# A change to a kernel

A Trainium2 kernel in raw Bass for eight cores. Each change is traced through the code before it is run; then its result is given, and at the end why.

## The inputs

From the reference program:

~~~python
kernel_name = 'mk_seq_postln_d1_jaxref_4096_177d2c'
~~~

The reference program's inputs, by name, type and shape, before any split over the cores:

~~~text
L0_attn_hidden_states: float32 [8, 2048, 4096]
L0_attn_in_proj_w: float32 [10304, 4096]
L0_attn_conv_weight: float32 [6144, 4]
L0_attn_conv_bias: float32 [6144]
L0_attn_dt_bias: float32 [64]
L0_attn_A_log: float32 [64]
L0_attn_D: float32 [64]
L0_attn_norm_weight: float32 [4096]
L0_attn_out_proj_w: float32 [4096, 4096]
L0_ffn_W_up: float32 [4096, 4096]
L0_ffn_gate_w: float32 [4, 4096]
L0_ffn_expert_bias: float32 [4]
L0_ffn_lora_A: float32 [4, 8, 4096]
L0_ffn_lora_B: float32 [4, 4096, 8]
~~~

## The kernel

This version passes the check below. Parts that the changes do not touch are left out, as marked.

~~~python
import contextlib
import numpy as np
import concourse.bass as bass
import concourse.mybir as mybir
from concourse.bass_utils import run_bass_kernel_spmd
F32 = mybir.dt.float32
BF16 = mybir.dt.bfloat16
AF = mybir.ActivationFunctionType
ALU = mybir.AluOpType
AX = mybir.AxisListType
O_BIG = 0
O_W = 131072
O_PH = 147456
O_HL = O_PH
O_TAB = O_PH + 4096
O_HBC = O_PH + 8192
O_XBC = O_PH + 14464
O_STATE = O_PH + 20608
O_SBF = O_PH + 22656
O_DTXS = O_PH + 24704
O_XTM = O_PH + 26752
O_YN = O_PH + 29312
O_YTMP = O_PH + 31360
O_YXD = O_PH + 35456
O_DM = O_PH + 39552
O_MW = O_PH + 43648
O_SCM = O_PH + 45696
O_SCG = O_PH + 49792
O_CACC = O_PH + 50304
O_EVAC = O_PH + 52352
O_STM = O_PH + 56448
O_C = O_PH + 58880
ARENA_F32 = 53184
class Steps:
    def __init__(self, sem, names):
        self.sem, self.names = sem, names.split()
    def at(self, n, name):
        return n * len(self.names) + self.names.index(name) + 1
    def all(self, n):
        return n * len(self.names)
class Seq:
    def __init__(self, sem):
        self.sem, self.n = sem, 0
    def inc(self, inst):
        inst.then_inc(self.sem, 1)
        self.n += 1
def build_mamba(L=2048):
    DM, II, CONV = 4096, 4096, 6144
    NCH = L // 128
    NBG = L // 256
    HP = L + 32
    GW = 8 * NCH
    TT = 512
    NT = L // TT
    nc = bass.Bass("TRN2", target_bir_lowering=False)
    stack = contextlib.ExitStack()
    def din(name, r, c):
        return nc.dram_tensor(name, [r, c], F32, kind="ExternalInput").ap().tensor
    def dint(name, r, c, dt):
        return nc.dram_tensor(name, [r, c], dt, kind="Internal").ap().tensor
# ... lines 61 to 84 left out
    out_fm = nc.dram_tensor("out_fm", [DM, L], F32, kind="ExternalOutput").ap().tensor
    def rows(t, w, r0, nr, c0, ncol):
        return bass.AP(t, r0 * w + c0, [[w, nr], [1, ncol]])
    ar32 = stack.enter_context(nc.sbuf_tensor("AR", [128, ARENA_F32], F32))
    ar16 = ar32.bitcast(BF16)
    PS = [stack.enter_context(nc.psum_tensor(f"PS{i}", [128, 512], F32)) for i in range(7)]
    PT = stack.enter_context(nc.psum_tensor("PT", [128, 512], F32))
    PB = PT.bitcast(BF16)
    PSA, PSB, PSC, PSD, PSE, PSF, PSG = PS
    def f32v(byte, n, p0=0, np_=128):
        return ar32[p0:p0 + np_, byte // 4:byte // 4 + n]
    def bfv(byte, n, p0=0, np_=128):
        return ar16[p0:p0 + np_, byte // 2:byte // 2 + n]
    def f32ap(byte, dims):
        return bass.AP(ar32, byte // 4, [[ARENA_F32, 128]] + dims)
    def bfap(byte, dims):
        return bass.AP(ar16, byte // 2, [[2 * ARENA_F32, 128]] + dims)
# ... lines 102 to 108 left out
    O_EB = O_C + 2368
# ... lines 110 to 117 left out
    O_NEGA, O_DTB, O_DREP = O_C + 3776, O_C + 4032, O_C + 4288
# ... lines 119 to 121 left out
    def xsl(tt, dc):
        return bfv(O_BIG + tt * 32768 + dc * 1024, 512)
    wbf = [bfv(O_W, 4096), bfv(O_W + 8192, 4096)]
    evac = [bfv(O_EVAC + 1024 * i, 512) for i in range(4)]
    O_T = [O_XBC + 4096 * i for i in range(8)]
# ... lines 127 to 132 left out
    def heads_rep(byte):
        return f32ap(byte, [[8, 8], [0, NCH], [1, 8]])
    def hl(c):
        return bfv(O_HL + c * 256, 128)
    def head_col(byte, h):
        return bass.AP(ar16, byte // 2 + h, [[2 * ARENA_F32, 128], [0, 128]])
    def tab_col(q, c, h):
        return f32v(O_TAB + (h // 8 % 2) * 16 * GW + (q * GW + c * 8 + h % 8) * 4, 1)
    def tab_rep(q, c, g):
        return f32ap(O_TAB + (g % 2) * 16 * GW + (q * GW + c * 8) * 4, [[1, 8], [0, 64]])
    def d_rep(g):
        return f32ap(O_DREP + g * 32, [[1, 8], [0, 64]])
    def hbcs(kb, cc, k, n=256):
        return bfv(O_HBC + kb % 2 * 3120 + (cc * 260 + k) * 2, n)
    def xbc(kb, cc, t0, n):
        return bfv(O_XBC + kb % 2 * 3072 + (cc * 256 + t0) * 2, n)
    state = f32v(O_STATE, 512)
    stm = f32v(O_STM, 512)
    sbf = [bfv(O_SBF + 1024 * i, 512) for i in range(2)]
    dtxs = [bfv(O_DTXS + 1024 * i, 512) for i in range(2)]
    xbtm = [bfv(O_XTM + 1280 * i, 640) for i in range(2)]
    xtm = [bfv(O_XTM + 1280 * i, 512) for i in range(2)]
    btm = [bfv(O_XTM + 1280 * i + 1024, 128) for i in range(2)]
    yn = [bfv(O_YN + 1024 * i, 512) for i in range(2)]
    ytmp = [f32v(O_YTMP + 2048 * i, 512) for i in range(2)]
    yxd = [f32v(O_YXD + 2048 * i, 512) for i in range(2)]
    dm_w = [f32v(O_DM + 2048 * i, 512) for i in range(2)]
    m_w = [bfv(O_MW + 1024 * i, 512) for i in range(2)]
    scm = [bfv(O_SCM + i * 256, 128) for i in range(16)]
    scg = [bfv(O_SCG + 256 * i, 128) for i in range(2)]
    cacc = [f32v(O_CACC + 1024 * i, 256) for i in range(2)]
    def ysl(tt, ic):
        return bfv(O_BIG + tt * 32768 + ic * 1024, 512)
    def zsl(oc):
        return f32v(O_BIG + oc * 2048, 512)
    o = O_PH
    xs = [f32v(o + 2048 * i, 512) for i in range(3)]
    rr = [f32v(o + 6144 + 2048 * i, 512) for i in range(3)]
    sq = [f32v(o + 12288 + 2048 * i, 512) for i in range(2)]
    acc1 = [f32v(o + 16384 + 2048 * i, 512) for i in range(2)]
    acc2 = [f32v(o + 20480 + 2048 * i, 512) for i in range(2)]
    mean = [f32v(o + 24576 + 2048 * i, 512) for i in range(2)]
    rstd = [f32v(o + 28672 + 2048 * i, 512) for i in range(2)]
    O_LR = o + 32768
    lr = [f32v(O_LR + 2048 * i, 512) for i in range(4)]
    gtile = [bfv(O_LR + 1024 * i, 512) for i in range(4)]
    ytile = [bfv(O_LR + 4096 + 1024 * i, 512) for i in range(4)]
    zb = bfv(O_LR + 8192, 512, 32, 32)
    O_LG = O_LR + 9216
    ohb = bfv(O_LG + 96, 16)
    bstT = bfv(O_LR + 9472, 4096, 32, 32)
    lgT = f32v(O_LR + 9472, 512, 0, 4)
    ohT = bfv(O_LR + 9472 + 2048, 512, 0, 4)
    zm = bfv(O_LR + 17664, 2048, 32, 32)
    O_AG = O_LR + 21760
    ag = bfv(O_AG, 2048)
    def sem(name):
        return stack.enter_context(nc.semaphore(name))
    d_cst, d_nw, d_cw, d_cb, d_zero = sem("d_cst"), sem("d_nw"), sem("d_cw"), sem("d_cb"), sem("d_zero")
    d_row = [sem(f"d_row{i}") for i in range(4)]
    d_x = [sem(f"d_x{i}") for i in range(NT)]
    d_wdt, d_tst = sem("d_wdt"), sem("d_tst")
    d_w = [sem(f"d_w{i}") for i in range(2)]
    d_ev = [sem(f"d_ev{i}") for i in range(4)]
    d_tab = [sem(f"d_tab{i}") for i in range(2)]
    d_hb = [sem(f"d_hb{i}") for i in range(2)]
    d_yn = [sem(f"d_yn{i}") for i in range(2)]
    d_gt = [sem(f"d_gt{i}") for i in range(4)]
    d_yt = [sem(f"d_yt{i}") for i in range(4)]
    d_pc, d_ag, d_bst = sem("d_pc"), sem("d_ag"), sem("d_bst")
    d_w2 = [sem(f"d_w2{i}") for i in range(2)]
    d_xs = [sem(f"d_xs{i}") for i in range(3)]
    d_rs = [sem(f"d_rs{i}") for i in range(3)]
    d_lr = [sem(f"d_lr{i}") for i in range(4)]
    d_lo = [sem(f"d_lo{i}") for i in range(4)]
    v_cst, p_cst, a_cst, g_cst = sem("v_cst"), sem("p_cst"), sem("a_cst"), sem("g_cst")
    p_mm, v_ev = sem("p_mm"), sem("v_ev")
    p_dt, a_dt = sem("p_dt"), sem("a_dt")
    VB = Steps(sem("v_tab"), "x one dtp a L S d ca")
    AB = Steps(sem("a_tab"), "abs exp ln eL eS ed")
    p_tab, p_lfm, v_hl, v_a2 = sem("p_tab"), sem("p_lfm"), sem("v_hl"), sem("v_a2")
    a_tap, v_conv, a_conv = sem("a_tap"), sem("v_conv"), sem("a_conv")
    PA = Steps(sem("p_a"), "tr m0 m1")
    VA = Steps(sem("v_a"), "min0 min1 scg scm0 scm1")
    AA = Steps(sem("a_a"), "xtm e0 e1")
    GA = Steps(sem("g_a"), "sbf dtxs")
    PY = Steps(sem("p_y"), "inter intra upd")
    VY = Steps(sem("v_y"), "eL y st")
    AY = Steps(sem("a_y"), "sq ln exp yr")
    GY = Steps(sem("g_y"), "xd stm yxd")
    v_seq = Seq(sem("v_seq"))
    VS_free = sem("v_ones")
    a_gt, v_gt = sem("a_gt"), sem("v_gt")
    p_g, v_r, v_acc, a_sq, g_acc = sem("p_g"), sem("v_r"), sem("v_acc"), sem("a_sq"), sem("g_acc")
    p_st, a_std = sem("p_st"), sem("a_std")
    VS = Steps(sem("v_st"), "mean sq var eps rstd")
    v_sub, g_h, v_h, a_h, g_ag = sem("v_sub"), sem("g_h"), sem("v_h"), sem("a_h"), sem("g_ag")
    PH = Steps(sem("p_head"), "z lgT ohT sel")
    VH = Steps(sem("v_head"), "lg zb lgt max oh ohT zm")
    NU = NCH * 8
    NKB = NBG * 8
    tiles = []
    gates = iter(range(32))
    for g in range(8):
        tiles += [("h", 32 + g), ("h", 40 + g)] + [("h", g * 4 + k) for k in range(4)]
        if g > 0:
            tiles += [("g", next(gates)) for _ in range(3 + (g == 7))]
    tiles += [("g", ic) for ic in gates]
    order = [(i, it) for it in range(NT) for i in (0, 1)] + [(i, it) for i in range(2, 80) for it in range(NT)]
    NM = len(order)
# ... lines 243 to 246 left out
    def ev_count(s, m):
        return (m - s) // 4 + 1
    t_first = 4.0 * (hbc_done[0] + 1)
    t_unit = [t_first + 14 + (4.0 * NM - t_first - 20) / NU * u for u in range(NU)]
# ... lines 251 to 259 left out
    for u, t in enumerate(t_unit):
# ... lines 261 to 265 left out
        if kb + 1 < NKB:
            steps += [(t + 3 + 1.0 * k, 1, ("conv", (kb + 1) * 6 + u % 2 * 3 + k)) for k in range(3)]
        if u % 2 == 0 and kb + 2 < NKB:
            steps.append((t + 0.5, 1, ("hb", kb + 2)))
        if c == 2 and g < 7:
            steps.append((t, 1, ("tab", g + 1)))
    steps = [x for _, _, x in sorted(steps, key=lambda x: x[:2])]
    HT = NT // 2
    group = []
    for mat, tts in ((0, range(HT)), (0, range(HT, NT)), (1, range(HT))) + tuple(
            (1, (tt,)) for tt in range(HT, NT)):
        for oc in range(32):
            for tt in tts:
                group.append((mat, oc, tt))
    NG = len(group)
    first = {}
    last_of = {}
    tile_of = []
    for G, (mat, oc, tt) in enumerate(group):
        t = (mat, oc, G // (32 * HT) if G < 96 * HT else 3 + (G - 96 * HT) // 32)
        n = first.setdefault(t, (len(first), G))[0]
        last_of[n] = G
        tile_of.append(n)
    first = {n: G for n, G in first.values()}
    NTILE = len(first)
    end_of = {(mat, tt): G for G, (mat, oc, tt) in enumerate(group) if oc == 31}
    stat_at = {(mat, tt): min(G + 1, NG - 1) for (mat, tt), G in end_of.items()}
    jobs_at = {G: [] for G in range(NG)}
    tail_jobs = []
    G, room = 0, 0.0
    for j in range(64 * NT):
        k, tt = j // (32 * NT), j // 32 % NT
        if k == 1 and tt == NT - 1:
            tail_jobs.append(j)
            continue
        if G < stat_at[k, tt] + 2:
            G, room = stat_at[k, tt] + 2, 0.0
        step = 0.8 if k == 0 else 0.5
        room += step
        jobs_at[G].append(j)
        if room >= 1.0:
            room -= 1.0
            G += 1
    done_at = {j: G for G in jobs_at for j in jobs_at[G]}
    head_at = {done_at[32 * tt + 31] + 3: tt for tt in range(NT)}
    def job(j):
        return j // (32 * NT), j // 32 % NT, j % 32
    block = stack.enter_context(nc.Block())
    def sync_prog(e):
        e.dma_start(cst, rows(cst_in, 512, 0, 128, 0, 512)).then_inc(d_cst, 16)
        for i, (t, n) in enumerate(csrc):
            e.dma_start(crow[i], rows(t, n, 0, 1, 0, n)).then_inc(d_row[i], 16)
        e.dma_start(nw_s, rows(nw_in, 32, 0, 128, 0, 32)).then_inc(d_nw, 16)
        e.dma_start(cw_s, rows(cw_in, 192, 0, 128, 0, 192)).then_inc(d_cw, 16)
        e.dma_start(cb_s, rows(cb_in, 48, 0, 128, 0, 48)).then_inc(d_cb, 16)
        e.wait_ge(g_cst, 1)
        e.dma_start(bass.AP(hbc_sp, 28, [[HP, 128], [128 * HP, 48], [1, 4]]),
                    bfap(O_HBC, [[4, 48], [1, 4]])).then_inc(d_zero, 16)
        for kind, *n in steps:
            if kind == "ev":
                m, = n
                i, it = order[m]
                k, t = tiles[i]
                e.wait_ge(v_ev, m + 1)
                dst = rows(hbc_sp, HP, t * 128, 128, 32 + it * TT, TT) if k == "h" else rows(
                    gate_sp, L, t * 128, 128, it * TT, TT)
                e.dma_start(dst, evac[m % 4]).then_inc(d_ev[m % 4], 16)
            elif kind == "T1":
                e.wait_ge(VB.sem, VB.at(0, "ca"))
                e.wait_ge(AB.sem, AB.at(0, "ed"))
                for q, t in enumerate((t_dtp, t_eL, t_eS, t_s1)):
                    e.dma_start(rows(tab_sp, 8 * GW, q * 128, 128, 0, 8 * GW), t).then_inc(d_tst, 16)
            elif kind == "tab":
                g, = n
                if g == 0:
                    e.wait_ge(d_tst, 64)
                elif g >= 2:
                    e.wait_ge(VY.sem, VY.at((g - 1) * NCH - 1, "st"))
                    e.wait_ge(GY.sem, GY.at((g - 1) * NCH - 1, "stm"))
                e.dma_start(f32ap(O_TAB + g % 2 * 16 * GW, [[GW, 4], [1, GW]]),
                            bass.AP(tab_sp, g * GW, [[8 * GW, 128], [128 * 8 * GW, 4], [1, GW]])).then_inc(
                                d_tab[g % 2], 16)
            elif kind == "hb":
                kb, = n
                g, t0 = kb // NBG, kb % NBG * 256 + 29
# ... lines 351 to 360 left out
                e.dma_start(bfap(O_HBC + kb % 2 * 3120 + 4 * 520, [[260, 2], [1, 259]]),
                            bass.AP(hbc_sp, (32 + g) * 128 * HP + t0, [[HP, 128], [1024 * HP, 2], [1, 259]])).then_inc(
                                d_hb[kb % 2], 16)
            elif kind == "yn":
                u, = n
                g, c = u // NCH, u % NCH
                e.wait_ge(AY.sem, AY.at(u, "yr"))
                e.dma_start(rows(yn_sp, II, c * 128, 128, g * 512, 512), yn[u % 2]).then_inc(d_yn[u % 2], 16)
        e.wait_ge(GY.sem, GY.all(NU))
        e.wait_ge(VY.sem, VY.all(NU))
# ... lines 371 to 378 left out
        def load_w(n):
            mat, oc, tt = group[first[n]]
            if n >= 2:
                e.wait_ge(p_g, last_of[n - 2] + 1)
            e.dma_start(wbf[n % 2], rows((wo_bf, wu_bf)[mat], DM, oc * 128, 128, 0, DM)).then_inc(d_w2[n % 2], 16)
        def load_gate(n):
            tt, ic = n // 32, n % 32
            s4 = n % 4
            if n >= 4:
                e.wait_ge(v_gt, n - 3)
            e.dma_start(gtile[s4], rows(gate_sp, L, ic * 128, 128, tt * TT, TT)).then_inc(d_gt[s4], 16)
            e.dma_start(ytile[s4], rows(yn_sp, II, tt * TT, TT, ic * 128, 128), transpose=True).then_inc(d_yt[s4], 16)
        def load_res(G):
            mat, oc, tt = group[G]
            if G >= 3:
                e.wait_ge(v_r, G - 2)
            if mat == 1:
                j = tt * 32 + oc
                e.wait_ge(d_lo[j % 4], 16 * (j // 4 + 1))
            e.dma_start(xs[G % 3], rows((xt, h1f_sp)[mat], L, oc * 128, 128, tt * TT, TT)).then_inc(d_xs[G % 3], 16)
        def load_ln(j):
            k, tt, ic = job(j)
            if j >= 4:
                e.wait_ge(d_lo[j % 4], 16 * (j // 4))
                if k == 0 or j < 32 * NT + 4:
                    e.wait_ge(a_h, min(j - 3, 32 * NT))
            else:
                e.wait_ge(v_gt, 32 * NT)
            G = gidx[k, ic, tt]
            e.wait_ge(d_rs[G % 3], 16 * (G // 3 + 1))
            e.dma_start(lr[j % 4], rows((r_sp, z_sp)[k], L, ic * 128, 128, tt * TT, TT)).then_inc(d_lr[j % 4], 16)
        gidx = {g: G for G, g in enumerate((m, o_, t) for m, o_, t in group)}
        load_w(0)
        for n in range(4):
            load_gate(n)
        load_w(1)
        for n in range(4, 32 * HT):
            load_gate(n)
        load_res(0)
        load_res(1)
        ngate = 32 * HT
        for G in range(NG):
            n = tile_of[G]
            if first[n] == G and 1 <= n < NTILE - 1:
                load_w(n + 1)
            if G + 2 < NG:
                load_res(G + 2)
            if ngate < 32 * NT:
                load_gate(ngate)
                ngate += 1
            if G + 1 < NG:
                for j in jobs_at[G + 1]:
                    load_ln(j)
        for s in range(4):
            e.wait_ge(d_lo[s], 16 * 16 * NT)
    def pe_prog(e):
        e.wait_ge(v_cst, 1)
        e.wait_ge(a_cst, 1)
        for i in range(4):
            e.wait_ge(d_row[i], 16)
            e.wait_ge(v_cst, 7 + i)
            n = csrc[i][1]
            e.matmul(PSG[0:128, 0:n], onesrow, crow[i], start=True, stop=True).then_inc(p_cst, 1)
        e.wait_ge(v_cst, 11)
        e.wait_ge(d_wdt, 16)
        for kind, *n in steps:
            if kind == "mm":
                m, r = n
                i, it = order[m]
                if r == 0:
                    if i == 0:
                        e.wait_ge(d_x[it], 16 * 32)
                        if it > 0:
# ... lines 452 to 462 left out
                for dc in range(8 * r, 8 * r + 8):
                    mm = e.matmul(ps[0:128, 0:TT], wbf[i % 2][:, dc * 128:(dc + 1) * 128], xsl(it, dc),
                                  start=(dc == 0), stop=(dc == 31))
                if r == 3:
                    mm.then_inc(p_mm, 1)
            elif kind == "T1":
                e.wait_ge(VB.sem, VB.at(0, "a"))
                e.wait_ge(a_dt, NT)
# ... lines 471 to 473 left out
                mm.then_inc(p_tab, 1)
            elif kind == "F":
                k, = n
                e.wait_ge(v_a2, k + 1)
# ... lines 478 to 480 left out
                mm.then_inc(p_lfm, 1)
            elif kind == "A":
                u, = n
                g, c = u // NCH, u % NCH
# ... lines 485 to 527 left out
        for G, (mat, oc, tt) in enumerate(group):
# ... lines 529 to 546 left out
            for mat_s, tt_s in stat_at:
                if stat_at[mat_s, tt_s] == G:
                    n = mat_s * NT + tt_s
                    e.wait_ge(v_acc, end_of[mat_s, tt_s] + 1)
                    e.wait_ge(g_acc, end_of[mat_s, tt_s] + 1)
                    if n > 0:
                        e.wait_ge(VS.sem, VS.at(n - 1, "var"))
                    e.matmul(PSE[0:128, 0:TT], ones128, acc1[tt_s % 2], start=True, stop=True)
                    e.matmul(PSF[0:128, 0:TT], ones128, acc2[tt_s % 2], start=True, stop=True).then_inc(p_st, 1)
            if G in head_at:
                t = head_at[G]
# ... lines 558 to 576 left out
            if G - 3 in head_at:
                t = head_at[G - 3]
                e.wait_ge(VH.sem, VH.at(t, "ohT"))
                e.matmul(PSG[32:64, 0:TT], selTb, ohT, start=True, stop=True).then_inc(PH.sem, 1)
    def act_prog(e):
        e.wait_ge(d_row[0], 16)
        e.activation(crow[0], crow[0], AF.Exp).then_inc(a_cst, 1)
        def tap(n):
            kb, cc = n // 6, n % 6
            g = kb // NBG
            t = g * 4 + cc if cc < 4 else (32, 40)[cc - 4] + g
            if cc == 0:
                e.wait_ge(d_hb[kb % 2], 32 * (kb // 2 + 1))
            if n >= 2:
                e.wait_ge(a_conv, n - 1)
            e.activation(cacc[n % 2], hbcs(kb, cc, 0), AF.Identity, scale=cw_s[:, t * 4:t * 4 + 1],
                         bias=cb_s[:, t:t + 1]).then_inc(a_tap, 1)
        for kind, *n in steps:
# ... lines 595 to 608 left out
                e.wait_ge(VB.sem, VB.at(0, "L"))
# ... lines 610 to 614 left out
            elif kind == "conv":
                n, = n
                if n == 0:
# ... lines 618 to 620 left out
                    e.wait_ge(g_cst, 2)
                if n % 6 == 0 and n >= 12:
                    e.wait_ge(PY.sem, PY.at(2 * (n // 6) - 3, "inter"))
                if n == 0 or n >= 6 and n % 3 == 0:
                    tap(n)
                if n < 5 or n >= 6 and n % 3 < 2:
                    tap(n + 1)
                e.wait_ge(v_conv, n + 1)
                e.activation(xbc(n // 6, n % 6, 0, 256), cacc[n % 2], AF.Silu).then_inc(a_conv, 1)
            elif kind == "A":
                u, = n
                r = u % 2
# ... lines 633 to 637 left out
                e.copy(xbtm[r], PB[:, 0:640]).then_inc(AA.sem, 1)
            elif kind == "B":
                u, = n
                for jb in range(2):
# ... lines 642 to 644 left out
                    e.activation(m_w[jb], dm_w[jb], AF.Exp).then_inc(AA.sem, 1)
            elif kind == "R":
                u, = n
                r = u % 2
# ... lines 649 to 653 left out
                e.activation(gcol2[r], gcol[r], AF.Ln, scale=1.0 / 512, bias=epsc).then_inc(AY.sem, 1)
                e.wait_ge(AY.sem, AY.at(u, "ln"))
                e.activation(gcol2[r], gcol2[r], AF.Exp, scale=-0.5).then_inc(AY.sem, 1)
                e.wait_ge(AY.sem, AY.at(u, "exp"))
                if u >= 2:
                    e.wait_ge(d_yn[r], 16 * (u // 2))
                e.activation(yn[r], yxd[r], AF.Identity, scale=gcol2[r]).then_inc(AY.sem, 1)
        def silu_gate(n):
            e.wait_ge(d_gt[n % 4], 16 * (n // 4 + 1))
            e.activation(gtile[n % 4], gtile[n % 4], AF.Silu).then_inc(a_gt, 1)
        def deviation(mat, tt):
            n = mat * NT + tt
            e.wait_ge(VS.sem, VS.at(n, "eps"))
            e.activation(rstd[n % 2], rstd[n % 2], AF.Sqrt).then_inc(a_std, 1)
        for n in range(32 * HT):
            silu_gate(n)
        ngate = 32 * HT
        for G, (mat, oc, tt) in enumerate(group):
            r = zsl(oc) if (mat, tt) == (1, NT - 1) else rr[G % 3]
            e.wait_ge(v_r, G + 1)
            if G >= 2:
                e.wait_ge(g_acc, G - 1)
            e.activation(sq[G % 2], r, AF.Square).then_inc(a_sq, 1)
            if (mat, tt) != (1, NT - 1):
                e.dma_start(rows((r_sp, z_sp)[mat], L, oc * 128, 128, tt * TT, TT), r).then_inc(d_rs[G % 3], 16)
            if ngate < 32 * NT:
                silu_gate(ngate)
                ngate += 1
            for mat_s, tt_s in stat_at:
                if stat_at[mat_s, tt_s] == G:
                    deviation(mat_s, tt_s)
            for j in jobs_at[G]:
                k, t, ic = job(j)
                e.wait_ge(g_h, j + 1)
                if k == 0:
                    e.dma_start(rows(h1f_sp, L, ic * 128, 128, t * TT, TT), lr[j % 4]).then_inc(d_lo[j % 4], 16)
                    e.activation(ysl(t, ic), lr[j % 4], AF.Copy).then_inc(a_h, 1)
                else:
                    e.dma_start(rows(out_fm, L, ic * 128, 128, t * TT, TT), lr[j % 4]).then_inc(d_lo[j % 4], 16)
        for j in tail_jobs:
            k, t, ic = job(j)
            if ic % 2 == 0:
                e.wait_ge(g_h, tail_jobs[0] + ic // 2 + 1)
            else:
                e.wait_ge(v_h, ic // 2 + 1)
            e.dma_start(rows(out_fm, L, ic * 128, 128, t * TT, TT), zsl(ic)).then_inc(d_lo[j % 4], 16)
    def dve_prog(e):
        e.wait_ge(d_cst, 16)
        e.tensor_copy(id128b, cst[:, 128:256]).then_inc(v_cst, 1)
        for p in (0, 64):
            e.tensor_copy(bfv(O_ID2, 64, p, 64), cst[p:p + 64, 128 + p:192 + p]).then_inc(v_cst, 1)
            e.tensor_scalar(bfv(O_NID2, 64, p, 64), cst[p:p + 64, 128 + p:192 + p], -1.0, None,
                            ALU.mult).then_inc(v_cst, 1)
        e.tensor_copy(selTb, selTf).then_inc(v_cst, 1)
        e.wait_ge(a_cst, 1)
        e.tensor_scalar(crow[0], crow[0], -1.0, None, ALU.mult).then_inc(v_cst, 1)
        for i in range(4):
            e.wait_ge(p_cst, i + 1)
            e.tensor_copy(crep[i], PSG[:, 0:csrc[i][1]]).then_inc(v_cst, 1)
        for kind, *n in steps:
            if kind == "ev":
                m, = n
                e.wait_ge(p_mm, m + 1)
                if m >= 4:
                    e.wait_ge(d_ev[m % 4], 16 * (m // 4))
                e.tensor_copy(evac[m % 4], (PSE, PSG)[m % 2][:, 0:TT]).then_inc(v_ev, 1)
            elif kind == "T0":
                e.wait_ge(a_dt, NT)
                e.wait_ge(v_cst, 11)
# ... lines 723 to 732 left out
                e.tensor_tensor(f32ap(O_T[4], [[GW, 8], [8, NCH], [1, 8]]), f32ap(O_T[3], [[GW, 8], [8, NCH], [1, 8]]),
                                heads_rep(O_NEGA), ALU.mult).then_inc(VB.sem, 1)
            elif kind == "T1":
                e.wait_ge(p_tab, 1)
                for t, ps in ((t_L, (PSA, PSB)), (t_S, (PSC, PSD))):
# ... lines 738 to 744 left out
                e.wait_ge(v_seq.sem, v_seq.n)
                e.tensor_tensor(t_S, t_S, t_L, ALU.subtract).then_inc(VB.sem, 1)
                e.wait_ge(AB.sem, AB.at(0, "ed"))
                e.tensor_tensor(t_s1, t_S, t_dtp, ALU.mult).then_inc(VB.sem, 1)
            elif kind == "E":
                k, = n
                if k == 0:
                    e.wait_ge(VB.sem, VB.at(0, "a"))
                else:
                    e.wait_ge(v_hl, k)
                v_seq.inc(e.tensor_copy(f32ap(O_A2, [[128, 4], [8, 8], [1, 8]]),
# ... lines 756 to 759 left out
            elif kind == "F":
# ... lines 761 to 764 left out
                e.tensor_tensor(bfv(O_HL + k * 1024, 512, 64, 64), PSF[64:128, 0:512],
                                bfv(O_HL + k * 1024, 512, 64, 64), ALU.subtract).then_inc(v_hl, 1)
            elif kind == "conv":
                n, = n
# ... lines 769 to 794 left out
            elif kind == "B" or kind == "C":
                u, = n
                g, c, r = u // NCH, u % NCH, u % 2
                if kind == "B":
                    e.wait_ge(AA.sem, AA.at(u, "xtm"))
                    if u >= 2:
                        e.wait_ge(VA.sem, VA.at(u - 2, "scm1"))
                    e.tensor_tensor(scg[r], PT[:, 320:448], triu, ALU.mult).then_inc(VA.sem, 1)
                    e.wait_ge(VA.sem, VA.at(u, "scg"))
                    if c == 0:
                        e.wait_ge(d_tab[g % 2], 16 * (g // 2 + 1))
                    if u >= 2:
                        e.wait_ge(PY.sem, PY.at(u - 2, "intra"))
                jb = 0 if kind == "B" else 1
                e.wait_ge(AA.sem, AA.at(u, f"e{jb}"))
                for j4 in range(4):
                    j = jb * 4 + j4
                    last = e.scalar_tensor_tensor(scm[r * 8 + j], scg[r], tab_col(0, c, g * 8 + j),
                                                  m_w[jb][:, j4 * 128:(j4 + 1) * 128], ALU.mult, ALU.mult)
                last.then_inc(VA.sem, 1)
            elif kind == "Z":
                u, = n
                g, c, r = u // NCH, u % NCH, u % 2
                e.wait_ge(PY.sem, PY.at(u, "inter"))
                if u >= 2:
                    e.wait_ge(AY.sem, AY.at(u - 2, "sq"))
                e.tensor_tensor(ytmp[r], PSB[:, 0:512], tab_rep(1, c, g), ALU.mult).then_inc(VY.sem, 1)
                e.wait_ge(PY.sem, PY.at(u, "intra"))
                e.wait_ge(VY.sem, VY.at(u, "eL"))
                e.tensor_tensor(ytmp[r], PSA[:, 0:512], ytmp[r], ALU.add).then_inc(VY.sem, 1)
            elif kind == "S":
                u, = n
                e.wait_ge(PY.sem, PY.at(u, "upd"))
# ... lines 828 to 834 left out
        e.wait_ge(GY.sem, GY.all(NU))
        e.tensor_scalar(ones128, ones128, 1.0 / 4096, None, ALU.mult).then_inc(VS_free, 1)
        def gate_mul(n):
            e.wait_ge(d_yt[n % 4], 16 * (n // 4 + 1))
            e.wait_ge(a_gt, n + 1)
            e.scalar_tensor_tensor(ysl(n // 32, n % 32), gtile[n % 4], nw_s[:, n % 32:n % 32 + 1], ytile[n % 4],
                                   ALU.mult, ALU.mult).then_inc(v_gt, 1)
        def statistics(mat, tt):
            n = mat * NT + tt
            m, r = mean[n % 2], rstd[n % 2]
            e.wait_ge(p_st, n + 1)
            if n >= 2:
                e.wait_ge(v_sub, 32 * (n - 1))
                e.wait_ge(g_h, 32 * (n - 1))
            e.tensor_copy(m, PSE[:, 0:TT]).then_inc(VS.sem, 1)
            e.wait_ge(VS.sem, VS.at(n, "mean"))
            e.tensor_tensor(r, m, m, ALU.mult).then_inc(VS.sem, 1)
            e.wait_ge(VS.sem, VS.at(n, "sq"))
            e.tensor_tensor(r, PSF[:, 0:TT], r, ALU.subtract).then_inc(VS.sem, 1)
            e.wait_ge(VS.sem, VS.at(n, "var"))
            e.tensor_scalar(r, r, 1e-5, None, ALU.add).then_inc(VS.sem, 1)
            e.wait_ge(a_std, n + 1)
            e.reciprocal(r, r).then_inc(VS.sem, 1)
        e.wait_ge(d_nw, 16)
        for n in range(32 * HT):
            gate_mul(n)
        ngate = 32 * HT
        for G, (mat, oc, tt) in enumerate(group):
            r = zsl(oc) if (mat, tt) == (1, NT - 1) else rr[G % 3]
            e.wait_ge(p_g, G + 1)
            e.wait_ge(d_xs[G % 3], 16 * (G // 3 + 1))
            if (mat, tt) != (1, NT - 1) and G >= 3:
                e.wait_ge(d_rs[G % 3], 16 * (G // 3))
                e.wait_ge(a_sq, G - 2)
                e.wait_ge(v_acc, G - 2)
            e.tensor_tensor(r, PS[G % 4][:, 0:TT], xs[G % 3], ALU.add).then_inc(v_r, 1)
            e.wait_ge(v_r, G + 1)
            if G > 0:
                e.wait_ge(v_acc, G)
            if oc == 0:
                n = mat * NT + tt
                if n >= 2:
                    e.wait_ge(p_st, n - 1)
                e.tensor_copy(acc1[tt % 2], r).then_inc(v_acc, 1)
            else:
                e.tensor_tensor(acc1[tt % 2], acc1[tt % 2], r, ALU.add).then_inc(v_acc, 1)
            if ngate < 32 * NT:
                gate_mul(ngate)
                ngate += 1
            for mat_s, tt_s in stat_at:
                if stat_at[mat_s, tt_s] == G:
                    statistics(mat_s, tt_s)
            for j in jobs_at[G]:
                k, t, ic = job(j)
                n = k * NT + t
                e.wait_ge(d_lr[j % 4], 16 * (j // 4 + 1))
                e.wait_ge(VS.sem, VS.at(n, "rstd"))
                e.tensor_tensor(lr[j % 4], lr[j % 4], mean[n % 2], ALU.subtract).then_inc(v_sub, 1)
            if G in head_at:
                t = head_at[G]
                e.wait_ge(PH.sem, PH.at(t, "z"))
                e.tensor_copy(lgT, PSG[0:4, 0:TT]).then_inc(VH.sem, 1)
                e.tensor_copy(zb, PSG[32:64, 0:TT]).then_inc(VH.sem, 1)
            if G - 1 in head_at:
                t = head_at[G - 1]
                e.wait_ge(PH.sem, PH.at(t, "lgT"))
                e.tensor_tensor(f32ap(O_LG, [[4, 4], [1, 4]]),
                                bass.AP(PSG, 0, [[512, 128], [4, 4], [1, 4]]),
                                f32ap(O_EB, [[0, 4], [1, 4]]), ALU.add).then_inc(VH.sem, 1)
                e.wait_ge(VH.sem, VH.at(t, "lgt"))
                e.tensor_reduce(f32v(O_LG + 64, 4), f32ap(O_LG, [[4, 4], [1, 4]]), AX.X, ALU.max).then_inc(VH.sem, 1)
                e.wait_ge(VH.sem, VH.at(t, "max"))
                e.tensor_tensor(bfap(O_LG + 96, [[4, 4], [1, 4]]), f32ap(O_LG, [[4, 4], [1, 4]]),
                                f32ap(O_LG + 64, [[1, 4], [0, 4]]), ALU.is_ge).then_inc(VH.sem, 1)
            if G - 2 in head_at:
                t = head_at[G - 2]
                e.wait_ge(PH.sem, PH.at(t, "ohT"))
                e.tensor_copy(ohT, PB[0:4, 0:TT]).then_inc(VH.sem, 1)
            if G - 3 in head_at:
                t = head_at[G - 3]
                e.wait_ge(PH.sem, PH.at(t, "sel"))
                e.tensor_tensor(zm[:, t * TT:(t + 1) * TT], PSG[32:64, 0:TT], zb, ALU.mult).then_inc(VH.sem, 1)
        n = 2 * NT - 1
        e.wait_ge(VS.sem, VS.at(n, "rstd"))
        for j in tail_jobs:
            k, t, ic = job(j)
            e.wait_ge(a_sq, end_of[1, t] - 31 + ic + 1)
            e.tensor_tensor(zsl(ic), zsl(ic), mean[n % 2], ALU.subtract).then_inc(v_sub, 1)
            if ic % 2 == 1:
                e.wait_ge(v_sub, j + 1)
                e.tensor_tensor(zsl(ic), zsl(ic), rstd[n % 2], ALU.mult).then_inc(v_h, 1)
    def pool_prog(e):
        def load_tile(i):
            k, t = tiles[i]
            e.dma_start(wbf[i % 2], rows(win_t, DM, (t + 32 * (k == "h")) * 128, 128, 0, DM)).then_inc(d_w[i % 2], 16)
        e.dma_start(bfap(O_T[0], [[64, 32], [1, 64]]),
                    bass.AP(win_t, 80 * 128 * DM, [[DM, 128], [128, 32], [1, 64]])).then_inc(d_wdt, 16)
        for it in range(NT):
            for dc in range(32):
                e.dma_start(xsl(it, dc), rows(xt, L, dc * 128, 128, it * TT, TT)).then_inc(d_x[it], 16)
            if it == 0:
                e.memset(zero, 0.0).then_inc(g_cst, 1)
                e.memset(epsc, 1e-5).then_inc(g_cst, 1)
                load_tile(0)
                load_tile(1)
        for kind, *n in steps:
            if kind == "w":
                i, = n
                e.wait_ge(p_mm, m_last[i - 2] + 1)
                load_tile(i)
                if 8 <= i < 72:
                    n = i - 8
                    e.dma_start(rows((wo_bf, wu_bf)[n // 32], DM, (n % 32) * 128, 128, 0, DM),
                                rows((wout_t, wup_t)[n // 32], DM, (n % 32) * 128, 128, 0, DM)).then_inc(d_pc, 16)
            elif kind == "A":
                u, = n
                g, c, r = u // NCH, u % NCH, u % 2
# ... lines 952 to 955 left out
                if c == 0:
                    e.memset(sbf[r], 0.0).then_inc(GA.sem, 1)
                    e.wait_ge(d_tab[g % 2], 16 * (g // 2 + 1))
                else:
                    e.wait_ge(VY.sem, VY.at(u - 1, "st"))
                    e.tensor_copy(sbf[r], state).then_inc(GA.sem, 1)
            elif kind == "B":
                u, = n
                g, c, r = u // NCH, u % NCH, u % 2
                e.wait_ge(AA.sem, AA.at(u, "xtm"))
                if u >= 2:
                    e.wait_ge(PY.sem, PY.at(u - 2, "upd"))
                e.tensor_tensor(dtxs[r], xtm[r], tab_rep(3, c, g), ALU.mult).then_inc(GA.sem, 1)
            elif kind == "X":
                u, = n
                g, c, r = u // NCH, u % NCH, u % 2
                if u >= 2:
                    e.wait_ge(AY.sem, AY.at(u - 2, "yr"))
                e.tensor_tensor(yxd[r], xtm[r], d_rep(g), ALU.mult).then_inc(GY.sem, 1)
                if u > 0:
                    e.wait_ge(VY.sem, VY.at(u - 1, "st"))
                if c == 0:
                    e.memset(stm, 0.0).then_inc(GY.sem, 1)
                else:
                    e.tensor_tensor(stm, state, tab_rep(2, c, g), ALU.mult).then_inc(GY.sem, 1)
            elif kind == "S":
                u, = n
                r = u % 2
# ... lines 984 to 992 left out
        e.memset(ag, 0.0).then_inc(g_ag, 1)
        e.dma_start(bstT, rows(loraB_st, DM, 0, 32, 0, DM)).then_inc(d_bst, 16)
        e.wait_ge(g_ag, 1)
        e.dma_start(bfap(O_AG, [[64, 32], [1, 4]]),
                    bass.AP(gwT, 0, [[4, 128], [128 * 4, 32], [1, 4]])).then_inc(d_ag, 16)
        e.dma_start(bfap(O_AG + 64, [[64, 32], [1, 32]]),
                    bass.AP(loraA_T, 0, [[32, 128], [128 * 32, 32], [1, 32]])).then_inc(d_ag, 16)
        for G, (mat, oc, tt) in enumerate(group):
            e.wait_ge(a_sq, G + 1)
            if G > 0:
                e.wait_ge(g_acc, G)
            if oc == 0:
                n = mat * NT + tt
                if n >= 2:
                    e.wait_ge(p_st, n - 1)
                e.tensor_copy(acc2[tt % 2], sq[G % 2]).then_inc(g_acc, 1)
            else:
                e.tensor_tensor(acc2[tt % 2], acc2[tt % 2], sq[G % 2], ALU.add).then_inc(g_acc, 1)
            for j in jobs_at[G]:
                k, t, ic = job(j)
                e.wait_ge(v_sub, j + 1)
                e.tensor_tensor(lr[j % 4], lr[j % 4], rstd[(k * NT + t) % 2], ALU.mult).then_inc(g_h, 1)
        for j in tail_jobs[::2]:
            k, t, ic = job(j)
            e.wait_ge(v_sub, j + 1)
            e.tensor_tensor(zsl(ic), zsl(ic), rstd[(2 * NT - 1) % 2], ALU.mult).then_inc(g_h, 1)
    block.tensor(pe_prog)
    block.vector(dve_prog)
    block.scalar(act_prog)
    block.gpsimd(pool_prog)
    block.sync(sync_prog)
    stack.close()
    return nc
def tile_w(wT, ntile):
    wT = np.asarray(wT, np.float32)
    out_dim = wT.shape[1]
    pad = ntile * 128 - out_dim
    if pad:
        wT = np.concatenate([wT, np.zeros((wT.shape[0], pad), np.float32)], axis=1)
    r = wT.reshape(32, 128, ntile, 128).transpose(2, 1, 0, 3)
    return np.ascontiguousarray(r.reshape(ntile * 128, 4096))
def make_consts():
    consts = np.zeros((128, 512), np.float32)
    ii, jj = np.arange(128)[:, None], np.arange(128)[None, :]
    consts[:, 0:128] = (ii <= jj)
    consts[:, 128:256] = np.eye(128)
    consts[0:64, 256:320] = np.eye(64)
    for e in range(4):
        consts[e, 320 + 8 * e:320 + 8 * e + 8] = 1.0
    consts[:, 352:480] = 1.0
    return consts
def kernel(**inp):
    a = {k: np.asarray(v, dtype=np.float32) for k, v in inp.items()}
    x = a["L0_attn_hidden_states"]
    B, L, DM = x.shape
# ... lines 1048 to 1068 left out
    res = run_bass_kernel_spmd(nc, in_maps, core_ids=list(range(B)))
    out = np.stack([np.ascontiguousarray(res.results[b]["out_fm"]).T for b in range(B)])
    return np.ascontiguousarray(out, dtype=np.float32)
~~~

## The check

Each version is built for the chip and then run in the instruction-level simulator with its race detector on. The run must end, and the outputs must be finite and agree with the reference within bounds. A version can fail by a data race, a semaphore race, a deadlock, NaN or inf, wrong values, a read of memory that it has not written, or a refusal by the build. The simulator fills memory that was never written with NaN and refuses most reads of bytes that still belong to an earlier tile. The race detector takes semaphore waits and drains, with what follows from them, as order. Queue order serves between TensorE's matmuls and transposes, except in the row-tile case below; on another engine it does not order a compute instruction's write after an earlier compute instruction's read, whatever the distance. It also counts as data races, when nothing orders them, two engines on one PSUM bank and 32-partition quadrant, reads included; two matmuls from different row tiles of one tiling mode into one bank and quadrant; and two Pool instructions in which different Q7 cores both read or both write the same 16 partitions, the cores being counted from each operand's start partition. A wait on an engine's compute instruction covers its earlier compute instructions. Most reads of SBUF or PSUM bytes last written under another tensor's name are refused, padding included.

## Change 1, to the kernel above

~~~diff
--- before.py
+++ after.py
@@ -163,8 +163,9 @@
     cacc = [f32v(O_CACC + 1024 * i, 256) for i in range(2)]
     def ysl(tt, ic):
         return bfv(O_BIG + tt * 32768 + ic * 1024, 512)
-    def zsl(oc):
-        return f32v(O_BIG + oc * 2048, 512)
+    def zsl(tt, oc):
+        slot = oc if tt < NT - 1 else 32 + oc if oc < 16 else oc - 16
+        return f32v(O_BIG + slot * 2048, 512)
     o = O_PH
     xs = [f32v(o + 2048 * i, 512) for i in range(3)]
     rr = [f32v(o + 6144 + 2048 * i, 512) for i in range(3)]
@@ -300,7 +301,7 @@
             continue
         if G < stat_at[k, tt] + 2:
             G, room = stat_at[k, tt] + 2, 0.0
-        step = 0.8 if k == 0 else 0.5
+        step = 0.8 if k == 0 else 2 / 3 if tt < HT else 0.5
         room += step
         jobs_at[G].append(j)
         if room >= 1.0:
@@ -310,6 +311,11 @@
     head_at = {done_at[32 * tt + 31] + 3: tt for tt in range(NT)}
     def job(j):
         return j // (32 * NT), j // 32 % NT, j % 32
+    def stays(mat, tt):
+        return mat == 1 and tt >= HT
+    def lnt(j):
+        k, tt, ic = job(j)
+        return zsl(tt, ic) if stays(k, tt) else lr[j % 4]
     block = stack.enter_context(nc.Block())
     def sync_prog(e):
         e.dma_start(cst, rows(cst_in, 512, 0, 128, 0, 512)).then_inc(d_cst, 16)
@@ -428,7 +434,8 @@
                 ngate += 1
             if G + 1 < NG:
                 for j in jobs_at[G + 1]:
-                    load_ln(j)
+                    if not stays(*job(j)[:2]):
+                        load_ln(j)
         for s in range(4):
             e.wait_ge(d_lo[s], 16 * 16 * NT)
     def pe_prog(e):
@@ -669,12 +676,12 @@
             silu_gate(n)
         ngate = 32 * HT
         for G, (mat, oc, tt) in enumerate(group):
-            r = zsl(oc) if (mat, tt) == (1, NT - 1) else rr[G % 3]
+            r = zsl(tt, oc) if stays(mat, tt) else rr[G % 3]
             e.wait_ge(v_r, G + 1)
             if G >= 2:
                 e.wait_ge(g_acc, G - 1)
             e.activation(sq[G % 2], r, AF.Square).then_inc(a_sq, 1)
-            if (mat, tt) != (1, NT - 1):
+            if not stays(mat, tt):
                 e.dma_start(rows((r_sp, z_sp)[mat], L, oc * 128, 128, tt * TT, TT), r).then_inc(d_rs[G % 3], 16)
             if ngate < 32 * NT:
                 silu_gate(ngate)
@@ -689,14 +696,14 @@
                     e.dma_start(rows(h1f_sp, L, ic * 128, 128, t * TT, TT), lr[j % 4]).then_inc(d_lo[j % 4], 16)
                     e.activation(ysl(t, ic), lr[j % 4], AF.Copy).then_inc(a_h, 1)
                 else:
-                    e.dma_start(rows(out_fm, L, ic * 128, 128, t * TT, TT), lr[j % 4]).then_inc(d_lo[j % 4], 16)
+                    e.dma_start(rows(out_fm, L, ic * 128, 128, t * TT, TT), lnt(j)).then_inc(d_lo[j % 4], 16)
         for j in tail_jobs:
             k, t, ic = job(j)
             if ic % 2 == 0:
                 e.wait_ge(g_h, tail_jobs[0] + ic // 2 + 1)
             else:
                 e.wait_ge(v_h, ic // 2 + 1)
-            e.dma_start(rows(out_fm, L, ic * 128, 128, t * TT, TT), zsl(ic)).then_inc(d_lo[j % 4], 16)
+            e.dma_start(rows(out_fm, L, ic * 128, 128, t * TT, TT), zsl(t, ic)).then_inc(d_lo[j % 4], 16)
     def dve_prog(e):
         e.wait_ge(d_cst, 16)
         e.tensor_copy(id128b, cst[:, 128:256]).then_inc(v_cst, 1)
@@ -860,10 +867,13 @@
             gate_mul(n)
         ngate = 32 * HT
         for G, (mat, oc, tt) in enumerate(group):
-            r = zsl(oc) if (mat, tt) == (1, NT - 1) else rr[G % 3]
+            r = zsl(tt, oc) if stays(mat, tt) else rr[G % 3]
             e.wait_ge(p_g, G + 1)
             e.wait_ge(d_xs[G % 3], 16 * (G // 3 + 1))
-            if (mat, tt) != (1, NT - 1) and G >= 3:
+            if (mat, tt) == (1, NT - 1) and oc >= 16:
+                j = (2 * NT - 2) * 32 + oc - 16
+                e.wait_ge(d_lo[j % 4], 16 * (j // 4 + 1))
+            elif not stays(mat, tt) and G >= 3:
                 e.wait_ge(d_rs[G % 3], 16 * (G // 3))
                 e.wait_ge(a_sq, G - 2)
                 e.wait_ge(v_acc, G - 2)
@@ -887,9 +897,12 @@
             for j in jobs_at[G]:
                 k, t, ic = job(j)
                 n = k * NT + t
-                e.wait_ge(d_lr[j % 4], 16 * (j // 4 + 1))
+                if stays(k, t):
+                    e.wait_ge(a_sq, end_of[k, t] + 1)
+                else:
+                    e.wait_ge(d_lr[j % 4], 16 * (j // 4 + 1))
                 e.wait_ge(VS.sem, VS.at(n, "rstd"))
-                e.tensor_tensor(lr[j % 4], lr[j % 4], mean[n % 2], ALU.subtract).then_inc(v_sub, 1)
+                e.tensor_tensor(lnt(j), lnt(j), mean[n % 2], ALU.subtract).then_inc(v_sub, 1)
             if G in head_at:
                 t = head_at[G]
                 e.wait_ge(PH.sem, PH.at(t, "z"))
@@ -919,10 +932,10 @@
         for j in tail_jobs:
             k, t, ic = job(j)
             e.wait_ge(a_sq, end_of[1, t] - 31 + ic + 1)
-            e.tensor_tensor(zsl(ic), zsl(ic), mean[n % 2], ALU.subtract).then_inc(v_sub, 1)
+            e.tensor_tensor(zsl(t, ic), zsl(t, ic), mean[n % 2], ALU.subtract).then_inc(v_sub, 1)
             if ic % 2 == 1:
                 e.wait_ge(v_sub, j + 1)
-                e.tensor_tensor(zsl(ic), zsl(ic), rstd[n % 2], ALU.mult).then_inc(v_h, 1)
+                e.tensor_tensor(zsl(t, ic), zsl(t, ic), rstd[n % 2], ALU.mult).then_inc(v_h, 1)
     def pool_prog(e):
         def load_tile(i):
             k, t = tiles[i]
@@ -1011,11 +1024,11 @@
             for j in jobs_at[G]:
                 k, t, ic = job(j)
                 e.wait_ge(v_sub, j + 1)
-                e.tensor_tensor(lr[j % 4], lr[j % 4], rstd[(k * NT + t) % 2], ALU.mult).then_inc(g_h, 1)
+                e.tensor_tensor(lnt(j), lnt(j), rstd[(k * NT + t) % 2], ALU.mult).then_inc(g_h, 1)
         for j in tail_jobs[::2]:
             k, t, ic = job(j)
             e.wait_ge(v_sub, j + 1)
-            e.tensor_tensor(zsl(ic), zsl(ic), rstd[(2 * NT - 1) % 2], ALU.mult).then_inc(g_h, 1)
+            e.tensor_tensor(zsl(t, ic), zsl(t, ic), rstd[(2 * NT - 1) % 2], ALU.mult).then_inc(g_h, 1)
     block.tensor(pe_prog)
     block.vector(dve_prog)
     block.scalar(act_prog)
~~~

### Trace

1. The hunks, in order, with `L=2048`, `NT=4`, `HT=2`, `TT=512`, `NG=256`.
- `zsl(tt, oc)`: f32 slots of 2048 bytes in O_BIG. tt 2 uses slots 0..31; tt 3 uses 32..47 for oc<16 and 0..15 for oc>=16.
- `step`: the pace of the k=1 jobs for tt 0 and 1 goes from 0.5 to 2/3.
- `stays`, `lnt`: mat 1 with tt 2 or 3 stays in SBUF.
- sync: `load_ln` is skipped for staying jobs (d_lr, d_lo, d_rs waits go with it).
- ACT: r comes from zsl for tt 2; no spill; the out DMA reads `lnt(j)`, incrementing d_lo.
- ACT, DVE and Pool tails: the new zsl signature.
- DVE add: a d_lo wait for tt 3, oc>=16.
- DVE job: an a_sq wait replaces d_lr; operand `lnt(j)`.
- Pool job: operand `lnt(j)`.

2. Schedule. G 0..63 is mat 0 tt 0/1, 64..127 mat 0 tt 2/3, 128..191 mat 1 tt 0/1, 192..223 mat 1 tt 2, 224..255 mat 1 tt 3. `end_of` gives (0,2)=126, (0,3)=127, (1,0)=190, (1,1)=191, (1,2)=223. The k=0 jobs of tt 2/3 start at 129 and take 64*0.8, about 51 groups, so they end near 180. The k=1 jobs start at stat_at 191+2=193. 64 jobs at 2/3 advance 42 groups with about 0.67 left over; rounding moves single jobs only. tt 2 needs G>=226, already met, so it starts at 235: job 192 at 235, 193 and 194 at 236, 195 and 196 at 237; job 192+i is at 235+ceil(i/2). Job 223 is at 251, below 256, so `jobs_at` has the key.

3. Do the new z slots overwrite a matmul operand still in use? zsl(2, oc) fills bytes 0..65535, which are ysl(0) and ysl(1). Those are read by mat 1 groups 128..191. DVE at G=192 first does `e.wait_ge(p_g, G + 1)`, and MATMULs complete in program order, so those reads are over. The heads of tt 0 and 1 fall near groups 93 and 119, earlier on PE. At G=224..239, slots 32..47 cover ysl(2); groups 192..223 are finished by p_g 225. ysl(3), at slots 48..63, is never written by zsl. These overlays are ordered.

4. Are operand reads of the staying tile ordered for tt 2? DVE writes r and increments v_r; ACT waits `v_r, G + 1` and squares. The subtract waits `a_sq, end_of[k, t] + 1` = 224, so every Square is done. It also waits for "rstd" of n=6, which follows p_st, before which PE waits `v_acc, end_of+1`; the acc1 reads are covered. Pool waits `v_sub, j + 1`, ACT's DMA waits `g_h, j + 1`. Each link closes. The operands are fp32 SBUF tiles starting at partition 0, the same kind as lr.

5. Are mean and rstd kept long enough? n=6 at G=224 waits v_sub and g_h >= 160, the jobs of n=4, which lie in groups 193 to about 214. n=7 at G=255 waits for 192, the jobs of n=5, ended by about 235. All are earlier in their queues, so neither a stale statistic nor a cycle appears.

6. Do the removed loads upset other counts? Jobs up to 191 still load with `d_lr[j % 4]`; no later job waits on d_lr. d_rs covers G up to 191 only, and no staying add waits on it. The final sync wait is 16*16*4=1024 per d_lo semaphore, the total of 64 stores each, so it is still reachable.

7. Can the new wait on d_lo hang? DVE at G=240+i waits for the store of job 192+i, placed at 235+ceil(i/2). i=0: group 235 against 240. i=7: 239 against 247. i=15: 243 against 255. ACT, Pool and DVE have passed the producing group in program order, so no cycle arises.

8. Does that wait identify its store? For G=240, j=192, the line is `e.wait_ge(d_lo[j % 4], 16 * (j // 4 + 1))`: d_lo[0] >= 784, meaning 49 stores: jobs 0, 4, ..., 192. The next stores on d_lo[0] are jobs 196 (G=237), 200 (G=239) and 204 (G=241). What keeps job 196's increments from arriving before job 192's are complete?

9. Before the change, the guard for one store per semaphore was in `load_ln`: `if j >= 4: e.wait_ge(d_lo[j % 4], 16 * (j // 4))`. The load of j came after store j-4 had landed, and store j came after that load through d_lr, v_sub and g_h. The diff skips `load_ln` for every j from 192, so that wait goes too. ACT issues store 196 after `e.wait_ge(g_h, j + 1)` alone, with v_r waits around it; Pool's g_h follows v_sub; DVE's v_sub follows a_sq and rstd. None of these depends on d_lo. DVE's d_lo waits begin only at G=240, after groups 237 and 239.

10. Might the shared ACT queue order the completions? The Trainium skill's DMA page says that completion is not FIFO per issuing engine, and that two DMAs in flight on one semaphore let a threshold pass on the later one's early engine increments. So 784 can be met with increments of 196 or 200 standing in for missing ones of 192. Even store 188 (tt 1) need not have landed when 192 is issued, since no load 192 waits for it.

11. A middle trip: G=244, j=196, threshold 800; job 200 (G=239) and job 204 (G=241) are already issuable. The last trip: G=255, j=207, d_lo[3] >= 832; jobs 211, 215 and 219 are at 245, 247 and 249. The same ambiguity holds for all 16 new waits, except that a v_r chain from an earlier d_lo wait may order some pairs. At G=240 none exists.

12. The consequence behind it is that DVE writes slot 0 at G=240 while store 192 may still be reading slot 0. That is a data race too, but it exists only because the semaphore wait is ambiguous. The tail stores also overlap on d_lo, and only the full total 1024 is awaited for them, which needs every increment.

13. Weighing: overlays, statistics, counts and progress close. The fault is the wait on `d_lo[j % 4]` at an intermediate count while several unordered stores raise the same semaphore, a consequence of dropping `load_ln` for staying tiles. It is structural and independent of timing for a detector that looks at which increments can meet a wait. The forecast is a semaphore race, with the resulting slot overwrite as the second label.

Verdict before the run: it fails with a semaphore race (chance of passing: 7 in 100).

### Result

The version failed with a semaphore race.

~~~text
SemaphoreRace: DVE (I-36349) waits for semaphore $150 d_lo0 >= 784, which can be met by Activation (I-42665) (incremented it to 768), Activation (I-42682) (incremented it to 784) and also by Activation (I-42696) (incremented it to 800), Activation (I-42710) (incremented it to 816): on hardware the wait may pass after either.
~~~

## Trying a fix

Steps 8 to 10 found it: d_lo0 >= 784 is the G=240 wait for store 192. Activation's increments to 768, 784, 800 and 816 belong to stores 188, 192, 196 and 200. ACT must wait out store j-4 before each staying store; that serves all 16 DVE waits.

~~~diff
--- before.py
+++ after.py
@@ -697,4 +697,6 @@
                     e.activation(ysl(t, ic), lr[j % 4], AF.Copy).then_inc(a_h, 1)
                 else:
+                    if stays(k, t):
+                        e.wait_ge(d_lo[j % 4], 16 * (j // 4))
                     e.dma_start(rows(out_fm, L, ic * 128, 128, t * TT, TT), lnt(j)).then_inc(d_lo[j % 4], 16)
         for j in tail_jobs:
~~~

Store 196 is now issued after d_lo[0] >= 784, so its increments follow those that DVE counts; the same holds up to job 207 at 832. The new waits name only stores issued earlier on ACT, so no cycle appears, and the total stays 1024. Tail stores remain unguarded, but they follow the last guarded store and only the full total is awaited after them. The main risk is a second fault in the overlays or left-out lines. Chance of passing: 88 in 100.

The patched version passed the check.

The run confirms that the waits before the staying stores cure the race; no chip ran it. ACT loses overlap between staying stores on one semaphore. "ACT must wait out store j-4 before each staying store" is too strong: by the code, waits before jobs 196 to 211 would do for the 16 DVE waits, and a separate semaphore per guarded slot is another way.

## Why change 1 failed

Among DMA stores that share a semaphore, an increment outside a wait's count is safe only when it is ordered after the wait or after the counted increments. The Trainium skill's DMA page gives the hazard of stores sharing a semaphore. Before the change, `load_ln` kept one store per d_lo semaphore in flight up to the tail jobs. The chip is exposed too: by the page's rule DVE could overwrite slot 0 while store 192 still reads it (not run).

The trace in hindsight. Steps 8 to 10 decided it, and the forecast semaphore race is what the run reported. Step 9 has a slip, "skips `load_ln` for every j from 192": the diff skips jobs 192 to 223, since 224 to 255 were tail jobs that never loaded. Its "None of these depends on d_lo" is also too broad: d_lo waits of up to 752 stand behind `v_r` and `v_sub` through `load_res` and `load_ln`, but none of them orders store 192 before store 196. The slot overwrite in step 12 is gone in the patched version, where the guarded stores make DVE's count unambiguous. The overlays in step 3 and the statistics in step 5 agree with that version's pass; step 3's heads rest partly on left-out PE lines.

To carry over. When a change removes a load whose wait kept one DMA store in flight per semaphore, list every store that can raise that semaphore before an intermediate-count wait passes; each increment that the wait does not count must be ordered after the wait or after the increments that it counts. A chain of waits before the later stores gives that order, and a semaphore that only the slot's own store raises leaves no such increment.
